# A change to a kernel

A Trainium2 kernel in raw Bass. Each change is traced through the code before it is run; then its result is given, and at the end why.

## The inputs

From the reference program:

~~~python
kernel_name = 'mk_cond_resid_d2_seqx_r4_3ade89'
~~~

The reference program's inputs, by name, type and shape:

~~~text
x: float32 [128, 64, 1024]
cond_128: float32 [128, 128]
fside_S_0: float32 [64]
L0_cond_weight: float32 [64, 16, 9]
L0_cond_c_weight: float32 [64, 128]
L1_cond_W0: float32 [128, 128]
L1_cond_b0: float32 [128]
L1_cond_W1: float32 [128, 128]
L1_cond_b1: float32 [128]
L1_cond_W2: float32 [128, 8]
L1_cond_b2: float32 [8]
L1_cond_weight: float32 [8, 64, 64, 1]
L1_cond_bias_k: float32 [8, 64]
~~~

## The kernel

This version passes the check below.

~~~python
from contextlib import ExitStack
import numpy as np
import concourse.bass as bass
from concourse import mybir
F32 = mybir.dt.float32
ALU = mybir.AluOpType
ACT = mybir.ActivationFunctionType
AX = mybir.AxisListType
P = 128
NS, C, L = 128, 64, 1024
G, TAPS, PAD = 4, 9, 4
CG = C // G
KQ = 2
CC = CG // KQ
PH = 4
NT = 3
S = 8
NU = NS // S
PR = S // 2
NP = NS // 2
H = L // 2
Q = H // 2
NJ = Q // PH
KE = 8
D = 128
XW = H + 2 * PAD
BANK = 512
RT = 4
RO = 4
CH = C // (RT * RO)
CK = 80
MLP_PARTS = {"condt": NS, "w0": D, "w1": D, "w2": KE, "b0": 1, "b1": 1, "fside": 1,
             "cw": C, "parity": 2, "pairs": NP, "turn": RO, "same": CG, "eye": P,
             "ones": P, "b2": KE}
MLP_COLS = sum(MLP_PARTS.values())
def build(nc, x, conv_w, mlp, const_w, mix_w, out):
    ctx = ExitStack()
    with ctx:
        def sb(name, shape, dt=F32):
            return ctx.enter_context(nc.sbuf_tensor(name, shape, dt))
        def ps(name, shape):
            return ctx.enter_context(nc.psum_tensor(name, shape, F32))
        def sem(name):
            return ctx.enter_context(nc.semaphore(name))
        xin = [sb(f"xin{i}", [P, CC, XW]) for i in range(2)]
        xph = [[sb(f"xph{i}{c}", [P, G, S // 2, NJ + 2, 2]) for c in range(2)] for i in range(2)]
        ycol = sb("ycol", [P, 2, S // 2, NJ // 16, PH, G, 8])
        ynat = [sb(f"ynat{i}", [P, S // 2, PH, 2, NJ, 2]) for i in range(2)]
        zout = sb("zout", [P, PR, L])
        mixt = sb("mixt", [P, C, NS])
        mixv = [sb(f"mixv{i}", [P, S, C]) for i in range(2)]
        wraw = sb("wraw", [P, NT * G + 1, C])
        wsum = wraw[:, 0:NT * G].rearrange("p (b g) c -> p b g c", b=NT)
        mlps = sb("mlps", [P, MLP_COLS])
        cut = dict(zip(MLP_PARTS, np.cumsum([0, *MLP_PARTS.values()])))
        condt, w0s, w1s, w2s, b0s, b1s, fsides, cws, parity, pairs, turn, same, eye, ones, b2s = (
            mlps[:, cut[n]:cut[n] + MLP_PARTS[n]] for n in MLP_PARTS)
        warm = sb("warm", [P, 1])
        negmax, esum, erec = sb("negmax", [P, 1]), sb("esum", [P, 1]), sb("erec", [P, 1])
        expv = sb("expv", [P, KE])
        att = sb("att", [P, RT * RO, KE])
        beta = sb("beta", [CK, NS])
        gsides = sb("gsides", [P, 2, C])
        gam = sb("gam", [P, NP])
        gamu = [sb(f"gamu{i}", [P, PR]) for i in range(2)]
        gprod = zout[:, 0, 0:KE * C].rearrange("p (e c) -> p e c", e=KE)
        attt = zout[:, 0, KE * C:].rearrange("p (o b) -> p o b", o=RO)
        mixw = zout[:, 1, 0:CH * P].rearrange("p (a c) -> p a c", a=CH)
        consts = zout[0:CK, 1, CH * P:]
        h1, h2 = zout[:, 2, 0:NS], zout[:, 2, NS:2 * NS]
        yps = ps("yps", [P, G * BANK])
        zps = ps("zps", [P, 4 * BANK])
        gps = zps[:, 2 * BANK:3 * BANK]
        sps = zps[:, 3 * BANK:4 * BANK]
        x_in = [sem(f"x_in{i}") for i in range(2)]
        x_first = sem("x_first")
        z_out = [sem(f"z_out{o}") for o in range(PR)]
        mlp_in, const_in, w_in, mix_in = (sem(n) for n in ("mlp_in", "const_in", "w_in", "mix_in"))
        zeroed = sem("zeroed")
        margins = sem("margins")
        turned = sem("turned")
        conv_begun, conv_done = sem("conv_begun"), sem("conv_done")
        ycol_made = sem("ycol_made")
        ynat_made = sem("ynat_made")
        mixv_made = sem("mixv_made")
        gam_mm = sem("gam_mm")
        gam_made = sem("gam_made")
        mix_begun, mix_done = sem("mix_begun"), sem("mix_done")
        z_made = sem("z_made")
        z_act, z_dve = sem("z_act"), sem("z_dve")
        last_mixes = sem("last_mixes")
        z_first = sem("z_first")
        w_sum = sem("w_sum")
        mm = sem("mm")
        act_mlp = sem("act_mlp")
        soft = sem("soft")
        beta_mm = sem("beta_mm")
        beta_made = sem("beta_made")
        const_eye = sem("const_eye")
        mix_eye = sem("mix_eye")
        const_mm = sem("const_mm")
        const_out = sem("const_out")
        const_sum = sem("const_sum")
        gam_cut = sem("gam_cut")
        agg_mm = sem("agg_mm")
        agg_out = sem("agg_out")
        def x_block(u, k, t, at, n):
            return x.rearrange("(u t s) (g k c) l -> u t k (s g) c l", t=2, s=S // 2, k=KQ, c=CC)[
                bass.ds(u, 1), t, k][:, :, :, at:at + n].rearrange("u q c l -> (u q) c l")
        def x_places(slot, i, k, t, at, n):
            first = C * i + 32 * k + t
            return xin[slot][first:C * i + 32 * k + 32:2][:, :, at - H * i + PAD:at - H * i + PAD + n]
        x_from, x_to = (0, H - PAD), (H + PAD, L)
        x_cut = [i * H + Q + PAD for i in range(2)]
        def x_piece(slot, u, i, k, t, part=None):
            at, to = ((x_from[i], x_to[i]) if part is None else
                      ((x_from[i], x_cut[i]), (x_cut[i], x_to[i]))[part])
            return x_places(slot, i, k, t, at, to - at), x_block(u, k, t, at, to - at)
        def z_rows(u, o):
            return out.rearrange("(b s) c l -> b (s c) l", s=2)[bass.ds(PR * u + o, 1)].rearrange("b p l -> (b p) l")
        def z_last(i, o):
            banks = (yps, zps)[i][:, 2 * BANK * (o // 2):2 * BANK * (o // 2) + 2 * BANK]
            return banks.rearrange("p (c i q j) -> p i c q j", c=2, i=2, q=PH)[:, o % 2]
        def out_last(i, o):
            return xin[0].rearrange("p c l -> p (c l)")[:, L * o + H * i:L * o + H * i + H]
        block = ctx.enter_context(nc.Block())
        @block.sync
        def _(sp):
            def load(u, slot):
                if not (isinstance(u, int) and u < 2):
                    sp.wait_ge(turned, 2 * u - 2)
                for i in range(2):
                    for t in range(2):
                        sp.dma_start(*x_piece(slot, u, i, 0, t)).then_inc(x_in[slot], 16)
            def store(u, o):
                sp.wait_ge(z_made, 8 * u + 2 * o + 2)
                sp.dma_start(z_rows(u, o), zout[:, o]).then_inc(z_out[o], 16)
            sp.dma_start(mlps[:], mlp).then_inc(mlp_in, 16)
            sp.dma_start(mixw, mix_w).then_inc(mix_in, 16)
            for k in range(KQ):
                for t in range(2):
                    sp.dma_start(*x_piece(0, 0, 0, k, t, 0)).then_inc(x_first, 16)
            for k in range(KQ):
                for t in range(2):
                    sp.dma_start(*x_piece(0, 0, 0, k, t, 1)).then_inc(x_in[0], 16)
            sp.dma_start(consts, const_w).then_inc(const_in, 16)
            load(1, 1)
            load(2, 0)
            load(3, 1)
            for u in range(2):
                store(u, 0)
                store(u, 1)
                load(u + 4, u % 2)
                store(u, 2)
                store(u, 3)
            with sp.Fori(3, NU // 2) as i:
                for c in range(2):
                    store(2 * i + c - 4, 0)
                    store(2 * i + c - 4, 1)
                    load(2 * i + c, c)
                    store(2 * i + c - 4, 2)
                    store(2 * i + c - 4, 3)
            for u in range(NU - 4, NU - 1):
                for o in range(PR):
                    store(u, o)
            for o in range(PR):
                sp.wait_ge(z_first, o + 1)
                sp.dma_start(z_rows(NU - 1, o)[:, 0:H], out_last(0, o)).then_inc(z_out[o], 16)
            for o in (0, 2, 1, 3):
                sp.wait_ge((z_act, z_dve)[o // 2], o % 2 + 1)
                sp.dma_start(z_rows(NU - 1, o)[:, H:L], out_last(1, o)).then_inc(z_out[o], 16)
            for o in range(PR):
                sp.wait_ge(z_out[o], 16 * NU + 16)
        @block.gpsimd
        def _(pool):
            def matrices(u, slot):
                if not (isinstance(u, int) and u < 2):
                    pool.wait_ge(z_made, 8 * u - 8)
                if isinstance(u, int) and u == 0:
                    pool.wait_ge(agg_out, 2 * CH)
                nc.gpsimd.tensor_copy(mixv[slot][:], mixt[:, :, bass.ds(S * u, S)].rearrange("p c b -> p b c")
                                      ).then_inc(mixv_made, 1)
                if isinstance(u, int) and u == 0:
                    pool.wait_ge(gam_made, 1)
                nc.gpsimd.tensor_copy(gamu[slot][:], gam[:, bass.ds(PR * u, PR)]).then_inc(gam_cut, 1)
            nc.gpsimd.memset(warm[:], 0.0).then_inc(zeroed, 1)
            pool.wait_ge(mlp_in, 16)
            pool.wait_ge(mix_in, 16)
            for a in range(CH):
                own = mixw[:, a].rearrange("p (d h g c) -> p d h g c", d=2, h=2, g=G)[:, :, :, a]
                nc.gpsimd.tensor_tensor(own, own, same.rearrange("p (h c) -> p h c", h=2).unsqueeze(1)
                                        .broadcast_to([P, 2, 2, 8]), ALU.add).then_inc(mix_eye, 1)
            pool.wait_ge(const_in, 16)
            experts = consts[0:C].rearrange("p (e c) -> p e c", e=KE)
            nc.gpsimd.tensor_tensor(experts, experts, eye[0:C, 0:C].unsqueeze(1).broadcast_to([C, KE, C]),
                                    ALU.add).then_inc(const_eye, 1)
            pool.wait_ge(const_out, 1)
            pool.wait_ge(soft, 2)
            nc.gpsimd.tensor_tensor(gprod, gprod, expv[:].unsqueeze(2).broadcast_to([P, KE, C]),
                                    ALU.mult).then_inc(const_sum, 1)
            for k, n in enumerate((4, 2, 1)):
                pool.wait_ge(const_sum, k + 1)
                nc.gpsimd.tensor_tensor(gprod[:, 0:n], gprod[:, 0:n], gprod[:, n:2 * n], ALU.add).then_inc(const_sum, 1)
            pool.wait_ge(const_sum, 4)
            for k in range(2):
                nc.gpsimd.tensor_scalar(gsides[:, k], gprod[:, 0], erec[:], parity[:, k:k + 1],
                                        ALU.mult, ALU.mult).then_inc(const_sum, 1)
            matrices(0, 0)
            matrices(1, 1)
            with pool.Fori(1, NU // 2) as i:
                for c in range(2):
                    matrices(2 * i + c, c)
        @block.scalar
        def _(act):
            def load(u, slot):
                if not (isinstance(u, int) and u < 2):
                    act.wait_ge(turned, 2 * u - 2)
                for i in range(2):
                    for t in range(2):
                        act.dma_start(*x_piece(slot, u, i, 1, t)).then_inc(x_in[slot], 16)
            def evacuate(u, slot, o):
                if o == 0:
                    act.wait_ge(gam_cut, u + 1)
                act.wait_ge(mix_done, 4 * u + o + 1)
                if not (isinstance(u, int) and u < 1):
                    act.wait_ge(z_out[o], 16 * u)
                for c in range(2):
                    at = 2 * BANK * (o % 2) + BANK * c
                    nc.scalar.activation(
                        zout[:, o].rearrange("p (i c j q) -> p c i j q", i=2, c=2, q=PH)[:, c],
                        zps[:, at:at + BANK].rearrange("p (q i j) -> p i j q", q=PH, i=2),
                        ACT.Identity, bias=gamu[slot][:, o:o + 1]).then_inc(z_made, 1)
            def evacuate_last(i, o, made):
                if i == 0 and o == 0:
                    act.wait_ge(gam_cut, NU)
                    act.wait_ge(turned, 2 * NU - 2)
                act.wait_ge(last_mixes, 4 * i + 2 * (o // 2) + 2)
                nc.scalar.activation(out_last(i, o).rearrange("p (c j q) -> p c j q", c=2, q=PH),
                                     z_last(i, o).rearrange("p c q j -> p c j q"),
                                     ACT.Identity, bias=gamu[1][:, o:o + 1]).then_inc(made, 1)
            def gather(a, i):
                act.wait_ge(agg_mm, 4 * a + 2 * i + 2)
                at = RT * RO * a + 2 * RO * i
                nc.scalar.activation(mixt[:, at:at + 2 * RO].rearrange("p c b -> p (c b)"),
                                     zps[:, 2 * BANK * i:2 * BANK * i + 2 * BANK], ACT.Copy).then_inc(agg_out, 1)
            act.dma_start(wraw[:], conv_w).then_inc(w_in, 16)
            for k in range(KQ):
                for t in range(2):
                    act.dma_start(*x_piece(0, 0, 1, k, t, 0)).then_inc(x_first, 16)
            act.wait_ge(zeroed, 1)
            nc.scalar.activation(warm[:], warm[:], ACT.Gelu)
            for t in range(2):
                act.dma_start(*x_piece(0, 0, 1, 0, t, 1)).then_inc(x_in[0], 16)
            act.wait_ge(mlp_in, 16)
            act.wait_ge(mm, 1)
            nc.scalar.activation(h1, sps[:, 0:NS], ACT.Gelu, bias=b0s).then_inc(act_mlp, 1)
            for t in range(2):
                act.dma_start(*x_piece(0, 0, 1, 1, t, 1)).then_inc(x_in[0], 16)
            act.wait_ge(mm, 2)
            nc.scalar.activation(h2, sps[:, NS:2 * NS], ACT.Gelu, bias=b1s).then_inc(act_mlp, 1)
            act.wait_ge(beta_mm, 1)
            nc.scalar.activation(beta[0:C], gps[0:C, 0:NS], ACT.Identity, bias=fsides[0:C]).then_inc(beta_made, 1)
            act.wait_ge(soft, 1)
            nc.scalar.activation(expv[:], sps[:, 2 * NS:2 * NS + KE], ACT.Exp, bias=negmax[:],
                                 accum_out=esum[:]).then_inc(act_mlp, 1)
            load(1, 1)
            for a in range(CH):
                gather(a, 0)
                gather(a, 1)
            load(2, 0)
            act.wait_ge(const_mm, 1)
            nc.scalar.activation(gprod.rearrange("p e c -> p (e c)"), gps, ACT.Copy).then_inc(const_out, 1)
            act.wait_ge(gam_mm, 1)
            nc.scalar.activation(gam[:], gps[:, 0:NP], ACT.Copy).then_inc(gam_made, 1)
            load(3, 1)
            for u in range(2):
                for o in range(PR):
                    evacuate(u, u, o)
                    if o == 1:
                        load(u + 4, u)
            with act.Fori(3, NU // 2) as i:
                for c in range(2):
                    for o in range(PR):
                        evacuate(2 * i + c - 4, c, o)
                        if o == 1:
                            load(2 * i + c, c)
            for u in range(NU - 4, NU - 1):
                for o in range(PR):
                    evacuate(u, u % 2, o)
            for o in range(PR):
                evacuate_last(0, o, z_first)
            for o in range(2):
                evacuate_last(1, o, z_act)
        @block.vector
        def _(dve):
            def phases(u, slot, c):
                if isinstance(u, int) and u == 0:
                    if c == 0:
                        dve.wait_ge(margins, 4)
                        dve.wait_ge(x_first, 128)
                    else:
                        dve.wait_ge(x_in[0], 128)
                else:
                    if c == 0:
                        dve.wait_ge(x_in[slot], 64 * u + 128 - 64 * slot)
                    if not (isinstance(u, int) and u < 2):
                        dve.wait_ge(conv_done, 4 * u - 4)
                nc.vector.transpose(
                    xph[slot][c][:].rearrange("q g s j t -> q j s g t"),
                    xin[slot][:, :, Q * c:Q * c + Q + 2 * PH].rearrange("q c (j p) -> q j c p", p=PH)).then_inc(turned, 1)
            def y_columns(u, g):
                dve.wait_ge(conv_done, 4 * u + g + 1)
                if g == 0 and not (isinstance(u, int) and u < 1):
                    dve.wait_ge(ynat_made, 2 * u)
                nc.vector.transpose(
                    ycol[:, :, :, :, :, g].rearrange("p i s j q c -> p i (s j) q c"),
                    yps[:, 2 * BANK * (g % 2):2 * BANK * (g % 2) + 2 * BANK]).then_inc(ycol_made, 1)
            def y_natural(u, slot, i):
                if i == 0:
                    dve.wait_ge(ycol_made, 4 * u + 4)
                    if not (isinstance(u, int) and u < 2):
                        dve.wait_ge(mix_done, 4 * u - 4)
                nc.vector.transpose(
                    ynat[slot][:, :, :, i].rearrange("p s q (j i) t -> p s j q (i t)", i=16),
                    ycol[:, i].rearrange("p s j q g c -> p (s j q g c)")).then_inc(ynat_made, 1)
            for i in range(2):
                nc.vector.memset(xin[i][0:C, :, 0:PAD], 0.0).then_inc(margins, 1)
                nc.vector.memset(xin[i][C:P, :, H + PAD:], 0.0).then_inc(margins, 1)
            nc.vector.memset(beta[C:CK], 1.0).then_inc(beta_made, 1)
            dve.wait_ge(w_in, 16)
            nc.vector.tensor_tensor(wsum[:, 1], wsum[:, 1], wraw[:, NT * G:].broadcast_to([P, G, C]),
                                    ALU.add).then_inc(w_sum, 1)
            dve.wait_ge(mm, 3)
            nc.vector.tensor_reduce(negmax[:], sps[:, 2 * NS:2 * NS + KE], AX.X, ALU.max, negate=True).then_inc(soft, 1)
            dve.wait_ge(act_mlp, 3)
            nc.vector.reciprocal(erec[:], esum[:]).then_inc(soft, 1)
            dve.wait_ge(soft, 2)
            nc.vector.tensor_scalar(att[:], expv[:].unsqueeze(1).broadcast_to([P, RT * RO, KE]),
                                    erec[:], None, ALU.mult).then_inc(soft, 1)
            dve.wait_ge(mm, 4)
            nc.vector.tensor_tensor(attt, sps[:, 0:NS].unsqueeze(1).broadcast_to([P, RO, NS]),
                                    turn.unsqueeze(2).broadcast_to([P, RO, NS]), ALU.mult).then_inc(soft, 1)
            phases(0, 0, 0)
            phases(0, 0, 1)
            y_columns(0, 0)
            y_columns(0, 1)
            phases(1, 1, 0)
            y_columns(0, 2)
            phases(1, 1, 1)
            y_columns(0, 3)
            y_natural(0, 0, 0)
            y_natural(0, 0, 1)
            def step(u, slot, more=True):
                for g in range(G):
                    y_columns(u, g)
                    if more and g < 2:
                        phases(u + 1, 1 - slot, g)
                for i in range(2):
                    y_natural(u, slot, i)
            for u in range(1, 3):
                step(u, u % 2)
            with dve.Fori(2, NU // 2) as i:
                for c in range(2):
                    step(2 * i - 1 + c, 1 - c)
            step(NU - 1, 1, more=False)
            dve.wait_ge(gam_cut, NU)
            for o in range(2, PR):
                dve.wait_ge(z_first, PR)
                dve.wait_ge(last_mixes, 8)
                nc.vector.tensor_scalar(out_last(1, o).rearrange("p (c j q) -> p c j q", c=2, q=PH),
                                        z_last(1, o).rearrange("p c q j -> p c j q"),
                                        gamu[1][:, o:o + 1], None, ALU.add).then_inc(z_dve, 1)
        @block.tensor
        def _(pe):
            def aggregate(a):
                for r in range(RT):
                    if a > 0 and r % 2 == 0:
                        pe.wait_ge(agg_out, 2 * a - 1 + r // 2)
                    nc.tensor.matmul(zps[:, BANK * r:BANK * r + BANK], mixw[32 * r:32 * r + 32, a],
                                     attt[32 * r:32 * r + 32].rearrange("p o b -> p (o b)"),
                                     start=True, stop=True).then_inc(agg_mm, 1)
            def conv(u, slot, g):
                if g == 0:
                    pe.wait_ge(turned, 2 * u + 2)
                if not (isinstance(u, int) and u < 1 and g < 2):
                    pe.wait_ge(ycol_made, 4 * u + g - 1)
                pe.sem_inc(conv_begun, 1)
                for b in range(NT):
                    for i in range(2):
                        rows = slice(C * i, C * i + C)
                        for c in range(2):
                            at = 2 * BANK * (g % 2) + BANK * i
                            last = nc.tensor.matmul(
                                yps[C * c:C * c + C, at:at + BANK].rearrange("p (s f) -> p s f", s=S // 2),
                                wsum[rows, b, g],
                                xph[slot][c][rows, g, :, b:b + NJ].rearrange("p s j t -> p s (j t)"),
                                start=b == 0, stop=b == NT - 1)
                last.then_inc(conv_done, 1)
            def mix(u, slot, o):
                if o == 0:
                    pe.wait_ge(ynat_made, 2 * u + 2)
                    pe.wait_ge(mixv_made, u + 1)
                if not (isinstance(u, int) and u < 1 and o < 2):
                    pe.wait_ge(z_made, 8 * u + 2 * o - 2)
                pe.sem_inc(mix_begun, 1)
                for c in range(2):
                    rows = slice(C * c, C * c + C)
                    at = 2 * BANK * (o % 2) + BANK * c
                    for s in range(2):
                        last = nc.tensor.matmul(
                            zps[C * s:C * s + C, at:at + BANK], mixv[slot][rows, 2 * o + s],
                            ynat[slot][rows, 2 * (o % 2) + s, :, :, :, o // 2].rearrange("p q i j -> p (q i j)"),
                            start=True, stop=True)
                last.then_inc(mix_done, 1)
            def mix_last(i, o):
                for c in range(2):
                    rows = slice(C * c, C * c + C)
                    for s in range(2):
                        last = nc.tensor.matmul(
                            z_last(i, o)[C * s:C * s + C, c], mixv[1][rows, 2 * o + s],
                            ynat[1][rows, 2 * (o % 2) + s, :, i, :, o // 2], start=True, stop=True)
                last.then_inc(last_mixes, 1)
            def step(u, slot):
                conv(u, slot, 0)
                conv(u, slot, 1)
                mix(u - 1, 1 - slot, 0)
                mix(u - 1, 1 - slot, 1)
                conv(u, slot, 2)
                conv(u, slot, 3)
                mix(u - 1, 1 - slot, 2)
                mix(u - 1, 1 - slot, 3)
            pe.wait_ge(mlp_in, 16)
            nc.tensor.matmul(sps[:, 0:NS], w0s, condt, start=True, stop=True).then_inc(mm, 1)
            nc.tensor.matmul(gps[0:C, 0:NS], cws, condt, start=True, stop=True).then_inc(beta_mm, 1)
            pe.wait_ge(act_mlp, 1)
            nc.tensor.matmul(sps[:, NS:2 * NS], w1s, h1, start=True, stop=True).then_inc(mm, 1)
            pe.wait_ge(act_mlp, 2)
            nc.tensor.matmul(sps[:, 2 * NS:2 * NS + KE], h2, w2s, start=True, stop=False)
            nc.tensor.matmul(sps[:, 2 * NS:2 * NS + KE], ones[0:1], b2s[0:1], start=False, stop=True).then_inc(mm, 1)
            pe.wait_ge(soft, 3)
            nc.tensor.matmul(sps[:, 0:NS], att[:].rearrange("p o e -> p (o e)"), eye,
                             start=True, stop=True).then_inc(mm, 1)
            pe.wait_ge(beta_made, 2)
            pe.wait_ge(soft, 4)
            pe.wait_ge(mix_eye, CH)
            aggregate(0)
            aggregate(1)
            aggregate(2)
            pe.wait_ge(w_sum, 1)
            conv(0, 0, 0)
            aggregate(3)
            conv(0, 0, 1)
            pe.wait_ge(agg_out, 2 * CH)
            pe.wait_ge(const_eye, 1)
            nc.tensor.matmul(gps, beta[:], consts, start=True, stop=True).then_inc(const_mm, 1)
            conv(0, 0, 2)
            conv(0, 0, 3)
            conv(1, 1, 0)
            pe.wait_ge(const_out, 1)
            pe.wait_ge(const_sum, 6)
            nc.tensor.matmul(gps[:, 0:NP], gsides[:].rearrange("p s c -> p (s c)"), pairs,
                             start=True, stop=True).then_inc(gam_mm, 1)
            conv(1, 1, 1)
            mix(0, 0, 0)
            pe.wait_ge(gam_made, 1)
            mix(0, 0, 1)
            conv(1, 1, 2)
            conv(1, 1, 3)
            mix(0, 0, 2)
            mix(0, 0, 3)
            step(2, 0)
            with pe.Fori(2, NU // 2) as i:
                for c in range(2):
                    step(2 * i - 1 + c, 1 - c)
            u = NU - 1
            for g in range(G):
                conv(u, 1, g)
            for o in range(PR):
                mix(u - 1, 0, o)
            pe.wait_ge(mixv_made, NU)
            pe.wait_ge(ycol_made, 4 * NU)
            for i in range(2):
                pe.wait_ge(ynat_made, 2 * NU - 1 + i)
                for o in range(PR):
                    if i == 1 and o % 2 == 0:
                        pe.wait_ge(z_made, 8 * u - 2 + o)
                    mix_last(i, o)
_p = np.arange(P)
K_CH = _p // 8 % 4 * CG + _p // 32 % 2 * 8 + _p % 8
def constants():
    c_in, phase_in = _p // PH % CG, _p % PH
    m = np.arange(C)
    c_out, phase_out = m // 32 * 8 + m % 8, m // 8 % PH
    residual = (c_in[:, None] == c_out) & (phase_in[:, None] == phase_out)
    parity = np.arange(NS)[:, None] % 2 == np.arange(2)
    pairs = np.arange(NS)[:, None] // 2 == np.arange(NP)
    turn = _p[:, None] // KE % RO == np.arange(RO)
    same = _p[:, None] // KE == np.arange(CG)
    return residual.astype(np.float32)[:, None], parity, pairs, turn, same
def conv_places(w):
    w = w.reshape(G, 2, 8, CG, TAPS).transpose(3, 0, 1, 2, 4)
    at = np.zeros((2, CG, PH, NT, G, 2, PH, 8), w.dtype)
    for b in range(NT):
        for p in range(PH):
            for q in range(PH):
                if 0 <= PH * b + p - q < TAPS:
                    at[:, :, p, b, :, :, q, :] = w[..., PH * b + p - q]
    return at.reshape(P, NT * G, C)
def kernel(**inputs):
    import concourse.bacc as bacc
    from concourse.bass_utils import run_bass_kernel_spmd
    a = {n: np.asarray(v) for n, v in inputs.items()}
    residual, parity, pairs, turn, same = constants()
    mix_w = a["L1_cond_weight"].reshape(KE, CH, RT, RO, C).transpose(2, 3, 0, 1, 4).reshape(P, CH, C)[:, :, K_CH]
    const_w = np.zeros((CK, KE * C), np.float32)
    const_w[:C] = a["L1_cond_weight"].reshape(KE * C, C).T
    const_w[C] = a["L1_cond_bias_k"].reshape(-1)
    mlp = np.zeros((P, MLP_COLS), np.float32)
    at = 0
    for name, v in {
            "condt": a["cond_128"].T, "w0": a["L1_cond_W0"], "w1": a["L1_cond_W1"], "w2": a["L1_cond_W2"],
            "b0": a["L1_cond_b0"][:, None], "b1": a["L1_cond_b1"][:, None], "fside": a["fside_S_0"][:, None],
            "cw": a["L0_cond_c_weight"].T, "parity": parity, "pairs": pairs, "turn": turn, "same": same,
            "eye": np.eye(P), "ones": np.ones((1, P)), "b2": a["L1_cond_b2"][None]}.items():
        mlp[:len(v), at:at + MLP_PARTS[name]] = v
        at += MLP_PARTS[name]
    arrays = {
        "x": a["x"], "conv_w": np.concatenate([conv_places(a["L0_cond_weight"]), residual], 1), "mlp": mlp,
        "const_w": const_w, "mix_w": mix_w,
    }
    arrays = {f"in_{n}": np.ascontiguousarray(v) for n, v in arrays.items()}
    nc = bacc.Bacc("TRN2", target_bir_lowering=False, num_devices=1)
    args = [nc.dram_tensor(n, v.shape, mybir.dt.from_np(v.dtype), kind="ExternalInput").ap() for n, v in arrays.items()]
    args.append(nc.dram_tensor("out", (NS, C, L), F32, kind="ExternalOutput").ap())
    build(nc, *args)
    r = run_bass_kernel_spmd(nc, [arrays], core_ids=[0])
    return r.results[0]["out"]
~~~

## The check

Each version is built for the chip and then run in the instruction-level simulator with its race detector on. The run must end, and the outputs must be finite and agree with the reference within bounds. A version can fail by a data race, a semaphore race, a deadlock, NaN or inf, wrong values, a read of memory that it has not written, or a refusal by the build. The simulator fills memory that was never written with NaN and refuses most reads of bytes that still belong to an earlier tile. The race detector takes semaphore waits and drains, with what follows from them, as order. Queue order serves between TensorE's matmuls and transposes, except in the row-tile case below; on another engine it does not order a compute instruction's write after an earlier compute instruction's read, whatever the distance. It also counts as data races, when nothing orders them, two engines on one PSUM bank and 32-partition quadrant, reads included; two matmuls from different row tiles of one tiling mode into one bank and quadrant; and two Pool instructions in which different Q7 cores both read or both write the same 16 partitions, the cores being counted from each operand's start partition. A wait on an engine's compute instruction covers its earlier compute instructions. Most reads of SBUF or PSUM bytes last written under another tensor's name are refused, padding included.

## Change 1, to the kernel above

~~~diff
--- before.py
+++ after.py
@@ -88,8 +88,8 @@
         mix_begun, mix_done = sem("mix_begun"), sem("mix_done")
         z_made = sem("z_made")
         z_act, z_dve = sem("z_act"), sem("z_dve")
-        last_mixes = sem("last_mixes")
-        z_first = sem("z_first")
+        last_conv, last_cols, last_nat, last_mixes = (
+            sem(n) for n in ("last_conv", "last_cols", "last_nat", "last_mixes"))
         w_sum = sem("w_sum")
         mm = sem("mm")
         act_mlp = sem("act_mlp")
@@ -118,11 +118,15 @@
             return x_places(slot, i, k, t, at, to - at), x_block(u, k, t, at, to - at)
         def z_rows(u, o):
             return out.rearrange("(b s) c l -> b (s c) l", s=2)[bass.ds(PR * u + o, 1)].rearrange("b p l -> (b p) l")
-        def z_last(i, o):
-            banks = (yps, zps)[i][:, 2 * BANK * (o // 2):2 * BANK * (o // 2) + 2 * BANK]
-            return banks.rearrange("p (c i q j) -> p i c q j", c=2, i=2, q=PH)[:, o % 2]
-        def out_last(i, o):
-            return xin[0].rearrange("p c l -> p (c l)")[:, L * o + H * i:L * o + H * i + H]
+        last_pairs = (0, 2, 1, 3)
+        def y_last(sh, g):
+            return yps[:, 2 * BANK * (g % 2):2 * BANK * (g % 2) + 2 * BANK].rearrange(
+                "p (i h f) -> p h i f", i=2, h=2)[:, g // 2]
+        def z_last(o):
+            return (yps, zps)[o % 2][:, 2 * BANK * (o // 2):2 * BANK * (o // 2) + 2 * BANK].rearrange(
+                "p (c f) -> p c f", c=2)
+        def out_last(o):
+            return xin[0].rearrange("p c l -> p (c l)")[:, L * o:L * o + L]
         block = ctx.enter_context(nc.Block())
         @block.sync
         def _(sp):
@@ -163,14 +167,12 @@
             for u in range(NU - 4, NU - 1):
                 for o in range(PR):
                     store(u, o)
+            for n, o in enumerate(last_pairs):
+                sp.wait_ge(z_act, n + 1)
+                sp.wait_ge(z_dve, n + 1)
+                sp.dma_start(z_rows(NU - 1, o), out_last(o)).then_inc(z_out[o], 16)
             for o in range(PR):
-                sp.wait_ge(z_first, o + 1)
-                sp.dma_start(z_rows(NU - 1, o)[:, 0:H], out_last(0, o)).then_inc(z_out[o], 16)
-            for o in (0, 2, 1, 3):
-                sp.wait_ge((z_act, z_dve)[o // 2], o % 2 + 1)
-                sp.dma_start(z_rows(NU - 1, o)[:, H:L], out_last(1, o)).then_inc(z_out[o], 16)
-            for o in range(PR):
-                sp.wait_ge(z_out[o], 16 * NU + 16)
+                sp.wait_ge(z_out[o], 16 * NU)
         @block.gpsimd
         def _(pool):
             def matrices(u, slot):
@@ -230,14 +232,6 @@
                         zout[:, o].rearrange("p (i c j q) -> p c i j q", i=2, c=2, q=PH)[:, c],
                         zps[:, at:at + BANK].rearrange("p (q i j) -> p i j q", q=PH, i=2),
                         ACT.Identity, bias=gamu[slot][:, o:o + 1]).then_inc(z_made, 1)
-            def evacuate_last(i, o, made):
-                if i == 0 and o == 0:
-                    act.wait_ge(gam_cut, NU)
-                    act.wait_ge(turned, 2 * NU - 2)
-                act.wait_ge(last_mixes, 4 * i + 2 * (o // 2) + 2)
-                nc.scalar.activation(out_last(i, o).rearrange("p (c j q) -> p c j q", c=2, q=PH),
-                                     z_last(i, o).rearrange("p c q j -> p c j q"),
-                                     ACT.Identity, bias=gamu[1][:, o:o + 1]).then_inc(made, 1)
             def gather(a, i):
                 act.wait_ge(agg_mm, 4 * a + 2 * i + 2)
                 at = RT * RO * a + 2 * RO * i
@@ -287,10 +281,14 @@
             for u in range(NU - 4, NU - 1):
                 for o in range(PR):
                     evacuate(u, u % 2, o)
-            for o in range(PR):
-                evacuate_last(0, o, z_first)
-            for o in range(2):
-                evacuate_last(1, o, z_act)
+            act.wait_ge(gam_cut, NU)
+            act.wait_ge(turned, 2 * NU - 2)
+            for n, o in enumerate(last_pairs):
+                act.wait_ge(last_mixes, n + 1)
+                nc.scalar.activation(
+                    out_last(o).rearrange("p (i c j q) -> p c i j q", i=2, c=2, q=PH)[:, 0],
+                    z_last(o)[:, 0].rearrange("p (q i j) -> p i j q", q=PH, i=2),
+                    ACT.Identity, bias=gamu[1][:, o:o + 1]).then_inc(z_act, 1)
         @block.vector
         def _(dve):
             def phases(u, slot, c):
@@ -362,14 +360,26 @@
             with dve.Fori(2, NU // 2) as i:
                 for c in range(2):
                     step(2 * i - 1 + c, 1 - c)
-            step(NU - 1, 1, more=False)
+            dve.wait_ge(ynat_made, 2 * NU - 2)
+            for sh in range(2):
+                for g in range(G):
+                    dve.wait_ge(last_conv, G * sh + g + 1)
+                    nc.vector.transpose(
+                        ycol[:, :, 2 * sh:2 * sh + 2, :, :, g].rearrange("p i s j q c -> p i (s j) q c"),
+                        y_last(sh, g)).then_inc(last_cols, 1)
+                dve.wait_ge(last_cols, G * sh + G)
+                dve.wait_ge(mix_done, 4 * NU - 8)
+                for i in range(2):
+                    nc.vector.transpose(
+                        ynat[1][:, 2 * sh:2 * sh + 2, :, i].rearrange("p s q (j i) t -> p s j q (i t)", i=16),
+                        ycol[:, i, 2 * sh:2 * sh + 2].rearrange("p s j q g c -> p (s j q g c)")).then_inc(last_nat, 1)
             dve.wait_ge(gam_cut, NU)
-            for o in range(2, PR):
-                dve.wait_ge(z_first, PR)
-                dve.wait_ge(last_mixes, 8)
-                nc.vector.tensor_scalar(out_last(1, o).rearrange("p (c j q) -> p c j q", c=2, q=PH),
-                                        z_last(1, o).rearrange("p c q j -> p c j q"),
-                                        gamu[1][:, o:o + 1], None, ALU.add).then_inc(z_dve, 1)
+            for n, o in enumerate(last_pairs):
+                dve.wait_ge(last_mixes, n + 1)
+                nc.vector.tensor_scalar(
+                    out_last(o).rearrange("p (i c j q) -> p c i j q", i=2, c=2, q=PH)[:, 1],
+                    z_last(o)[:, 1].rearrange("p (q i j) -> p i j q", q=PH, i=2),
+                    gamu[1][:, o:o + 1], None, ALU.add).then_inc(z_dve, 1)
         @block.tensor
         def _(pe):
             def aggregate(a):
@@ -412,13 +422,29 @@
                             ynat[slot][rows, 2 * (o % 2) + s, :, :, :, o // 2].rearrange("p q i j -> p (q i j)"),
                             start=True, stop=True)
                 last.then_inc(mix_done, 1)
-            def mix_last(i, o):
+            def conv_last(sh, g):
+                if sh == 0 and g < 2:
+                    pe.wait_ge(ycol_made, 4 * NU - 5 + g)
+                if sh == 1:
+                    pe.wait_ge(last_cols, g + 1)
+                for b in range(NT):
+                    for i in range(2):
+                        rows = slice(C * i, C * i + C)
+                        for c in range(2):
+                            last = nc.tensor.matmul(
+                                y_last(sh, g)[C * c:C * c + C, i].rearrange("p (s f) -> p s f", s=2),
+                                wsum[rows, b, g],
+                                xph[1][c][rows, g, 2 * sh:2 * sh + 2, b:b + NJ].rearrange("p s j t -> p s (j t)"),
+                                start=b == 0, stop=b == NT - 1)
+                last.then_inc(last_conv, 1)
+            def mix_last(o):
                 for c in range(2):
                     rows = slice(C * c, C * c + C)
                     for s in range(2):
                         last = nc.tensor.matmul(
-                            z_last(i, o)[C * s:C * s + C, c], mixv[1][rows, 2 * o + s],
-                            ynat[1][rows, 2 * (o % 2) + s, :, i, :, o // 2], start=True, stop=True)
+                            z_last(o)[C * s:C * s + C, c], mixv[1][rows, 2 * o + s],
+                            ynat[1][rows, 2 * (o % 2) + s, :, :, :, o // 2].rearrange("p q i j -> p (q i j)"),
+                            start=True, stop=True)
                 last.then_inc(last_mixes, 1)
             def step(u, slot):
                 conv(u, slot, 0)
@@ -472,19 +498,19 @@
             with pe.Fori(2, NU // 2) as i:
                 for c in range(2):
                     step(2 * i - 1 + c, 1 - c)
-            u = NU - 1
-            for g in range(G):
-                conv(u, 1, g)
+            pe.wait_ge(turned, 2 * NU)
+            for sh in range(2):
+                for g in range(G):
+                    conv_last(sh, g)
             for o in range(PR):
-                mix(u - 1, 0, o)
+                mix(NU - 2, 0, o)
             pe.wait_ge(mixv_made, NU)
-            pe.wait_ge(ycol_made, 4 * NU)
-            for i in range(2):
-                pe.wait_ge(ynat_made, 2 * NU - 1 + i)
-                for o in range(PR):
-                    if i == 1 and o % 2 == 0:
-                        pe.wait_ge(z_made, 8 * u - 2 + o)
-                    mix_last(i, o)
+            pe.wait_ge(last_cols, 2 * G)
+            for o in last_pairs:
+                pe.wait_ge(last_nat, 2 * (o % 2) + 2)
+                if o % 2 == 1:
+                    pe.wait_ge(z_made, 8 * NU - 12 + 2 * (o // 2))
+                mix_last(o)
 _p = np.arange(P)
 K_CH = _p // 8 % 4 * CG + _p // 32 % 2 * 8 + _p % 8
 def constants():
~~~

### Trace

1. The hunks in order.
   - Semaphores: `z_first` goes; `last_conv`, `last_cols` and `last_nat` arrive.
   - Helpers: `last_pairs`, `y_last(sh, g)` on `yps`, `z_last(o)` on `yps`/`zps`, and `out_last(o)` on `xin[0]`.
   - Sync: four whole-row stores for the last unit; final waits on `z_out[o]` become `16 * NU`.
   - Scalar: `evacuate_last` is replaced by a loop over `last_pairs`, column half c=0, incrementing `z_act`.
   - Vector: `step(NU - 1, 1, more=False)` is replaced by half-unit transposes through `ycol` into `ynat[1]`; then c=1 evacuations increment `z_dve`.
   - Tensor: `conv_last(sh, g)`, a new `mix_last(o)`, and a new tail order with new waits.

2. Counts with NU = 16. Units 0..14 give `ycol_made` 60, `ynat_made` 30, `mix_done` 60 and `z_made` 120. `phases(15, 1, ·)` still runs inside `step(14, 0)`, since the Fori covers u = 3..14, so `turned` reaches 32. The waits `turned` 32, `ynat_made` 30, `mix_done` 56 and `ycol_made` 59/60 are all reachable.

3. Does the tail deadlock? PE runs `conv_last(0,0..3)`, whose only waits are `ycol_made` 59 and 60. DVE then raises `last_cols` 1..4. `conv_last(1,g)` waits `last_cols` g+1, met by the sh=0 transposes. DVE's wait on `mix_done` 56 is met by mix(13,3) in PE's `step(14, 0)`. `mix(14, o)` needs `ynat_made` 30, `mixv_made` 15 and `z_made` up to 116, which ACT supplies. `last_nat` reaches 4, `last_mixes` 4, and `z_act` and `z_dve` 4 each. `z_out[o]` ends at 15·16 + 16 = 256 = 16·NU. No cycle appears.

4. Shapes. `y_last` splits 1024 columns as i=2, h=2, f=256, and picks h = g//2: [128, 2, 256]. The matmul output is s=2 by 128, 256 columns, inside one bank. The moving operand is `2*sh:2*sh+2` by NJ·2 = 128, also 256. The DVE output has 2·8·4·8 = 512 elements against 2·256; (s j) merges because 512 = 4·128. The `ynat` transposes carry 1024 elements on both sides, and (i t) merges to 32. `out_last` ends at 4096 of xin's 8·520 = 4160 words. No operand is illegal by these counts.

5. Does `start` in one half-bank destroy the other half? The Trainium skill's PSUM page says `first_mm` clears bits over the whole bank × quadrants, not data. g=0's accumulation is finished before g=2's first matmul, in PE order. The four (i, c) groups open within one g sit in different bank × quadrant places: i picks the bank, c picks partitions 0-63 or 64-127. The sums survive.

6. Which banks does each g use? g=0: banks 0,1 half 0. g=1: banks 2,3 half 0. g=2: banks 0,1 half 1. g=3: banks 2,3 half 1. The waits are:
   - `if sh == 0 and g < 2: pe.wait_ge(ycol_made, 4 * NU - 5 + g)`
   - `if sh == 1: pe.wait_ge(last_cols, g + 1)`

   For sh=0, g=0 the wait is 59: y_columns(14,2) has left banks 0,1. For g=1 it is 60: banks 2,3 are free. Those two close.

7. What holds `conv_last(0, 2)` back? Neither condition is true, so no wait runs. DVE, after `dve.wait_ge(last_conv, 1)`, reads `y_last(0, 0)` in banks 0,1 on all partitions. PE meanwhile passes from `conv_last(0, 1)` into `conv_last(0, 2)`, which writes banks 0,1 on all four quadrants. The bytes are disjoint, but the same PSUM page guards by bank × quadrant, not by address, and PE write against DVE read collides. No semaphore raised by that transpose (`last_cols` 1) is waited on by PE before this write. The pair is unordered. `conv_last(0, 3)` against the transpose of `y_last(0, 1)` in banks 2,3 has the same gap.

8. Does sh=1 fare better? `conv_last(1, 0)` waits `last_cols` 1, which frees half 0 bytes only. The transpose of `y_last(0, 2)`, in banks 0,1, raises `last_cols` to 3 and may still be reading. `conv_last(1, 1)` waits 2 while g=3's read gives 4. `conv_last(1, 2)` waits 3, but the transpose of `y_last(1, 0)` raises 5. More unordered pairs of the same kind.

9. `ycol` and `ynat[1]` on DVE: the sh=0 writes follow `ynat_made` 30, so y_natural(14) has finished reading. The sh=1 column writes touch other s places than the sh=0 natural reads. `ynat[1]` was last read by mix(13), covered by `mix_done` 56. These close.

10. `mix_last` into `yps` for o=0,2 follows `last_cols` 8, so every column transpose is done. For o=1, `z_last(1)` is zps banks 0,1. Their last reader is `evacuate(14, 0, 2)`, which completes at `z_made` 112+6 = 118. The code waits `8 * NU - 12 + 2 * (o // 2)` = 116, and 118 for o=3, where `evacuate(14, 0, 3)` ends at 120. Could another wait imply it? mix(14,3) waits 112+6−2 = 116 only; `last_nat` comes from DVE, which has waited for nothing past 56 mixes. So PE may overwrite banks that ACT still reads, here the very bytes. A second race, later than the first.

11. Remaining accesses. ACT writes `xin[0]` after `turned` 30, which covers phases(14). DVE's writes follow `last_mixes`, and PE had `turned` 32 before that. The last evacuations split by bank, c=0 to ACT and c=1 to DVE. The stores wait for both `z_act` and `z_dve`. Clean.

12. Weighing: no refusal, uninitialised read or deadlock is found before the tail. The first fault met is PE's `conv_last(0, 2)` writing banks 0,1 with nothing ordering it after DVE's read of `y_last(0, 0)`; it stands on every schedule, as no wait joins the pair. The short `z_made` wait comes later. A PSUM data race is the forecast.

Verdict before the run: it fails with a data race (chance of passing: 2 in 100).

### Result

The version failed with a data race.

~~~text
PsumBankConflict: PSUM bank conflict (core 0): DVE READ(yps) and the earlier PE WRITE(yps) both use PSUM bank 0, partitions 0-31, and nothing orders them: the earlier instruction is PE instruction #1001 and engine DVE is only synchronized with PE instructions through #980.
Prior Instruction I-1368 :  PE Matmult out=[dt.float32@yps_set+256:[[2048, 64], [1, 256]]] in=[dt.float32@xph10_set+1060:[[2112, 64], [132, 2], [1, 128]], dt.float32@wraw_set+640:[[832, 64], [1, 64]]] start_tensor_calc=False stop_tensor_calc=True tile_size=(64, 64) tile_position=(0, 0) 
Current Instruction I-814 : DVE StreamTranspose wait:S[last_conv]>=1 out=[dt.float32@ycol_set:[[4096, 128], [2048, 2], [32, 32], [1, 8]]] in=[dt.float32@yps_set:[[2048, 128], [512, 2], [1, 256]]]  update:S[last_cols]++1
~~~

## Trying a fix

Step 7 found this: PE #1001, `yps_set+256`, is the ninth matmul of `conv_last(0, 2)`; DVE's `last_conv` >= 1 covers only through #980. Each conv needs `last_cols` from two transposes earlier, curing step 8 too. Step 10's short `z_made` count is also mended.

~~~diff
--- before.py
+++ after.py
@@ -426,6 +426,6 @@
                 if sh == 0 and g < 2:
                     pe.wait_ge(ycol_made, 4 * NU - 5 + g)
-                if sh == 1:
-                    pe.wait_ge(last_cols, g + 1)
+                else:
+                    pe.wait_ge(last_cols, G * sh + g - 1)
                 for b in range(NT):
                     for i in range(2):
@@ -510,5 +510,5 @@
                 pe.wait_ge(last_nat, 2 * (o % 2) + 2)
                 if o % 2 == 1:
-                    pe.wait_ge(z_made, 8 * NU - 12 + 2 * (o // 2))
+                    pe.wait_ge(z_made, 8 * NU - 10 + 2 * (o // 2))
                 mix_last(o)
 _p = np.arange(P)
~~~

The third to eighth convs now wait for `last_cols` 1 to 6, the last transpose from their bank pair. DVE needs only convs already issued, and `mix_done` 56 precedes the tail, so no cycle appears. `z_made` 118 and 120 are reachable, since `evacuate(14, o)` raises 120. The remaining risk is a fault in the final evacuations or stores that the first stop hid; their waits appear sufficient, so a pass is likely. Chance of passing: 90 in 100.

The patched version passed the check.

The run confirms both edits together; neither was tested alone, and the patched version was not run on a chip. The patch cures the fault: a write now follows the last transpose out of its bank pair. It gives up filling one half while DVE reads the other. "Each conv needs `last_cols`" is too wide: the first two rely on `ycol_made` 59 and 60.

## Why change 1 failed

The deciding rule, no two engines on one bank and 32-partition quadrant at a time, stands in the check and on the Trainium skill's PSUM page. Before the change, `conv(u, 1, g)` waited for `ycol_made` `4 * u + g - 1`, the previous transpose out of its own bank pair.

A chip is exposed too: that page measured wrong reads and `PSUM_COLLISION` when such accesses overlap, disjoint columns included. Whether these two overlap in time was not run.

The trace in hindsight. The forecast of a data race was right, and step 7 named the very pair that stopped the run. Steps 6, 7, 8 and 10 hold on recount.

The failing run settles only step 7's first pair. Its g=3 pair, step 8's pairs and step 10's short `z_made` wait were not reached on their own. The code supports them, and the patched version orders them all, with `z_made` waits of 118 and 120.

To carry over. When a change splits a PSUM bank into halves so that TensorE can fill one while another engine reads the other, check that waits order each write with each read of that bank and quadrant by the other engine, in one direction or the other, whichever bytes they touch.
